# A change to a kernel

A Trainium2 kernel in Tile for eight cores. Each change is traced through the code before it is run; then its result is given, and at the end why.

## The inputs

From the reference program:

~~~python
kernel_name = 'mk_seq_postln_d1_jaxref_r8_88bb48'
~~~

The reference program's inputs, by name, type and shape, before any split over the cores:

~~~text
L0_attn_X: bfloat16 [8, 256, 256]
L0_attn_ln_g: bfloat16 [256]
L0_attn_ln_b: bfloat16 [256]
L0_attn_Wq: bfloat16 [256, 256]
L0_attn_bq: bfloat16 [256]
L0_attn_Wk: bfloat16 [256, 256]
L0_attn_bk: bfloat16 [256]
L0_attn_Wv: bfloat16 [256, 256]
L0_attn_bv: bfloat16 [256]
L0_attn_Wo: bfloat16 [256, 256]
L0_attn_bo: bfloat16 [256]
L0_ffn_gate_w: bfloat16 [64, 256]
L0_ffn_gate_up_proj: bfloat16 [64, 256, 192]
L0_ffn_down_proj: bfloat16 [64, 96, 256]
L0_ffn_shared_gate_w: bfloat16 [192, 256]
L0_ffn_shared_up_w: bfloat16 [192, 256]
L0_ffn_shared_down_w: bfloat16 [256, 192]
~~~

## The kernel

This version passes the check below.

~~~python
import numpy as np
import ml_dtypes
import concourse.bass as bass
from concourse import mybir
BF = mybir.dt.bfloat16
F32 = mybir.dt.float32
F16 = mybir.dt.float16
F32R = mybir.dt.float32r
ALU = mybir.AluOpType
ACTF = mybir.ActivationFunctionType
AX = mybir.AxisListType
CORES = ("core_a", "core_b", "hbm")
EPS = 1e-5
E, CAP, I = 64, 64, 96
EG = 8
def input_shard_spec():
    return {"L0_attn_X": (CORES, None, None), "L0_ffn_gate_up_proj": (CORES, None, None), "L0_ffn_down_proj": (CORES, None, None)}
def _consts():
    a = np.zeros((128, 520), np.float32)
    p = np.arange(128)[:, None]
    f = np.arange(128)[None, :]
    a[:, 0:128] = p == f
    a[:, 128:256] = 1.0
    a[:, 256:384] = np.where(f > p, -1e30, 0.0)
    a[:, 384:512] = np.where(f < p, -1e30, 0.0)
    q = np.arange(128)
    a[:, 512] = (q // 16) % 2 == 0
    a[:, 513] = (q // 16) % 2 == 1
    a[:, 514:516] = 0.25 * a[:, 512:514]
    a[:, 516] = q % 32 == 16
    a[:, 517] = q % 32 == 0
    c = np.zeros((128, 800), np.float32)
    c[:, 0:512] = np.tile(np.repeat(np.arange(64) + 1, 2), 4)[None, :]
    c[:, 512:640] = p < f
    c[:, 640:768] = (p % 8 == f % 8) & (p // 8 < f // 8)
    c[:, 768] = np.arange(128) // 2 + 1
    c[:, 769] = np.arange(128) % 2 == 0
    c[:, 770] = np.arange(128) % 2 == 1
    s = np.zeros((128, 2, 4, 64, 2), np.float32)
    for row in range(128):
        kind, el = (row % 32) // 16, row % 16
        s[row, el // 8, el % 8 // 2, :, el % 2] = -1.0 if kind else 2.0 * (np.arange(64) - 31)
    w = np.zeros((128, 15, 128), np.float32)
    w[:, 7] = p < f
    w[:, 8:] = 1.0
    return tuple(v.astype(ml_dtypes.bfloat16) for v in (a, c, s.reshape(128, 1024), w.reshape(128, 1920)))
def kernel(tc, ins, outs):
    nc = tc.nc
    out = outs[0]
    sp, act, dve, pool, pe = nc.sync, nc.scalar, nc.vector, nc.gpsimd, nc.tensor
    ca, cc_, cs_, cw_ = _consts()
    cadram = nc.inline_tensor(ca, name="kca")
    ccdram = nc.inline_tensor(cc_, name="kcc")
    csdram = nc.inline_tensor(cs_, name="kcs")
    cwdram = nc.inline_tensor(cw_, name="kcw")
    from contextlib import ExitStack
    with ExitStack() as st:
        sb = st.enter_context(tc.sbuf_pool(name="sb", bufs=1))
        pst = ExitStack()
        ps = pst.enter_context(tc.psum_pool(name="ps", bufs=1))
        st.enter_context(tc.manual_schedule())
        def T(shape, dt, name, **kw):
            return sb.tile(shape, dt, name=name, **kw)
        def PA(k, name):
            return ps.tile([128, 1024], F32, name=name, tag=f"A{k}")
        def PB(k, name):
            return ps.tile([128, 2, 512], F32, name=name, tag=f"B{k}")
        x = T([128, 2, 256], BF, "x")
        sp.dma_start(out=x[:], in_=ins["L0_attn_X"][0].rearrange("(i p) d -> p i d", p=128))
        ca_ = T([128, 520], BF, "ca")
        act.dma_start(out=ca_[:], in_=cadram[:, :])
        ident, ones, maskneg, maskT = (ca_[:, i * 128:(i + 1) * 128] for i in range(4))
        rows = T([1, 6, 256], BF, "rows")
        W = {n: T([128, 2, 256], F32R, n) for n in ("Wq", "Wk", "Wv", "Wo")}
        def ldrow(q, i, n):
            q.dma_start(out=rows[:, i, :], in_=ins["L0_attn_" + n][:].unsqueeze(0))
        def ldw(n):
            pool.dma_start(out=W[n][:], in_=ins["L0_attn_" + n][:, :].rearrange("(k p) d -> p k d", p=128))
        ldrow(act, 4, "bq")
        ldrow(act, 5, "bk")
        ldrow(sp, 0, "ln_g")
        ldrow(sp, 1, "ln_b")
        warm = T([128, 256], BF, "warm")
        dve.memset(warm[:], 1.0)
        pid = dve.partition_id()
        eps_w = T([1, 1], F32, "eps_w")
        dve.memset(eps_w[:], 0.0)
        act.activation(out=eps_w[:], in_=eps_w[:], func=ACTF.Sqrt)
        epsb = T([128, 1], F32, "epsb")
        dve.memset(epsb[:], EPS)
        ldrow(sp, 2, "bv")
        ldrow(sp, 3, "bo")
        gw = T([64, 256], BF, "gw")
        sp.dma_start(out=gw[:], in_=ins["L0_ffn_gate_w"][:, :])
        cst = T([128, 800], BF, "cst")
        sp.dma_start(out=cst[:], in_=ccdram[:, :])
        iota, U, Lmat = cst[:, 0:512], cst[:, 512:640], cst[:, 640:768]
        sg = T([96, 2, 256], BF, "sg")
        sp.dma_start(out=sg[:], in_=ins["L0_ffn_shared_gate_w"][:, :].rearrange("(k p) d -> p k d", p=96))
        su = T([96, 2, 256], BF, "su")
        sp.dma_start(out=su[:], in_=ins["L0_ffn_shared_up_w"][:, :].rearrange("(k p) d -> p k d", p=96))
        sd = T([128, 2, 192], BF, "sd")
        sp.dma_start(out=sd[:], in_=ins["L0_ffn_shared_down_w"][:, :].rearrange("(k p) d -> p k d", p=128))
        bob = T([128, 256], BF, "bob")
        sp.dma_start(out=bob[:], in_=ins["L0_attn_bo"][:].unsqueeze(0).to_broadcast([128, 256]))
        xb = T([128, 2, 256], F32R, "xb")
        wgu = T([128, 2 * EG * 192 + 32], BF, "wgu")
        for k in range(2):
            sp.dma_start(out=wgu[:, k * EG * 192:(k + 1) * EG * 192].rearrange("p (e f) -> p e f", e=EG),
                         in_=ins["L0_ffn_gate_up_proj"][:, k * 128:(k + 1) * 128, :].rearrange("e p f -> p e f"))
        wdn = T([96, EG, 256], BF, "wdn")
        sp.dma_start(out=wdn[:], in_=ins["L0_ffn_down_proj"][:, :, :].rearrange("e p f -> p e f"))
        ahead = T([128, 8, 128], BF, "ahead")
        pid_sp = sp.partition_id()
        sp.dma_start(out=ahead[:].rearrange("p t f -> p (t f)"), in_=cwdram[:, bass.ds(pid_sp * 128, 1024)])
        xall = T([128, 8, 2, 256], BF, "xall")
        mfull = T([128, 8, 128], BF, "mfull")
        mwall = T([128, 8, 16], BF, "mwall")
        wwall = T([128, 8, 18], BF, "wwall")
        shall = T([96, 8, 512], BF, "shall")
        eall = [T([128, 8, 256], BF, f"eall{q}") for q in range(4)]
        p8all = T([128, 8, 256], BF, "p8all")
        fin = [T([128, 8, 256], BF, f"fin{i}") for i in range(2)]
        pw = T([1, 1], F32, "pw")
        pool.memset(pw[:], 1.0)
        mhalf = T([128, 2], F32, "mhalf")
        pool.memset(mhalf[:], -0.5)
        ldw("Wq")
        ldw("Wk")
        ldw("Wv")
        cc = st.enter_context(tc.collective(replica_groups=[list(range(8))], shared_outs=[xall[:], mfull[:], mwall[:], wwall[:], shall[:], p8all[:], *(t[:] for t in eall), fin[0][:], fin[1][:]], sems=13))
        sem_x0, sem_x1, sem_c, sem_m, sem_w, sem_s, sem_p, *sem_ef = cc.sems
        sem_e, sem_f = sem_ef[:4], sem_ef[4:]
        def warmup(tile, n):
            for _ in range(n):
                pe.matmul(tile, lhsT=warm[:, 0:128], rhs=warm[:], start=True, stop=True)
        def rstd(mv, rs):
            pool.tensor_scalar(out=mv[:, 1::2], in0=mv[:, 1::2], scalar1=EPS, scalar2=None, op0=ALU.add)
            pool.tensor_tensor(out=rs, in0=mv[:, 1::2], in1=mhalf[:, 0:rs.shape[-1]], op=ALU.pow)
        def rstd_act(var, rs):
            act.activation(out=rs, in_=var, func=ACTF.Sqrt, bias=epsb[:])
            dve.reciprocal(out=rs, in_=rs)
        zt = []
        for k in range(2):
            zt.append(PA(k, f"zt{k}"))
        wu = PB(0, "wu")
        warmup(wu[:, 0, 0:256], 16)
        mv1 = T([128, 2, 2], F32, "mv1")
        rs1 = T([128, 2], F32, "rs1")
        z = [T([128, 256], F32R, f"z{i}") for i in range(2)]
        s6 = T([128, 2, 6], F32, "s6")
        for i in range(2):
            dve.bn_stats(out=s6[:, i], in_=x[:, i, :])
            dve.bn_aggr(out=mv1[:, i], in_=s6[:, i])
        kcol = T([128, 6], F32, "kcol")
        dve.tensor_copy(out=kcol[:], in_=ca_[:, 512:518])
        rstd_act(mv1[:, :, 1], rs1[:])
        idf = T([128, 128], F32R, "idf")
        act.copy(out=idf[:], in_=ident)
        act.activation(out=eps_w[:], in_=eps_w[:], func=ACTF.Exp)
        pcb = PB(1, "pc")
        pc = pcb[:, 0, :]
        cols = T([128, 12], F32, "cols")
        def rowcols(c, i):
            for k in range(2):
                pe.matmul(pc[:, c + k:c + k + 1], lhsT=rows[:, i, k * 128:(k + 1) * 128], rhs=ones[0:1, 0:1], start=True, stop=True)
        rowcols(0, 0)
        rowcols(2, 1)
        warmup(wu[:, 0, 0:256], 2)
        dve.tensor_scalar(out=z[0][:], in0=x[:, 0, :], scalar1=mv1[:, 0, 0:1], scalar2=rs1[:, 0:1], op0=ALU.subtract, op1=ALU.mult)
        dve.tensor_scalar(out=z[1][:], in0=x[:, 1, :], scalar1=mv1[:, 1, 0:1], scalar2=rs1[:, 1:2], op0=ALU.subtract, op1=ALU.mult)
        dve.tensor_copy(out=cols[:, 0:4], in_=pc[:, 0:4])
        xT = T([128, 2, 256], F32R, "xT")
        for i in range(2):
            for k in range(2):
                pe.transpose(zt[k][:, i * 128:(i + 1) * 128].bitcast(F32R), z[i][:, k * 128:(k + 1) * 128], idf[:])
        rowcols(4, 4)
        rowcols(6, 5)
        warmup(wu[:, 0, 0:256], 4)
        act.activation(out=xT[:, 0, :], in_=zt[0][:, 0:256], func=ACTF.Identity, scale=cols[:, 0:1], bias=cols[:, 2:3])
        dve.tensor_scalar(out=xT[:, 1, :], in0=zt[1][:, 0:256], scalar1=cols[:, 1:2], scalar2=cols[:, 3:4], op0=ALU.mult, op1=ALU.add)
        bocol = T([128, 2], F32, "bocol")
        xT0 = T([128, 2, 256], BF, "xT0")
        xps = zt[0][:, 512:768].bitcast(BF).rearrange("p (k t) -> p k t", k=2)
        for k in range(2):
            for i in range(2):
                pe.transpose(xps[:, k, i * 128:(i + 1) * 128], x[:, i, k * 128:(k + 1) * 128], ident)
        act.copy(out=xT0[:], in_=xps)
        biq = T([128, 2], F32, "biq")
        bik = T([128, 2, 2], F32, "bik")
        dve.tensor_scalar(out=biq[:], in0=pc[:, 4:6], scalar1=0.25, scalar2=None, op0=ALU.mult)
        for r in range(2):
            dve.tensor_scalar(out=bik[:, r], in0=pc[:, 6:8], scalar1=kcol[:, r:r + 1], scalar2=None, op0=ALU.mult)
        ldw("Wo")
        csel = T([128, 2, 4, 128], F32R, "csel")
        nmp = [T([128, 2, 128], BF, f"nmp{u}") for u in range(8)]
        for u in range(8):
            pool.memset(nmp[u][:], 0.0)
        QT = T([128, 2, 256], F32R, "QT")
        KT = [T([128, 256], F32R, f"KT{g}") for g in range(4)]
        P = [T([128, 4, 384], F16, f"P{g}") for g in range(4)]
        ntS = [T([128, 2, 128], BF, f"ntS{u}") for u in range(8)]
        va = T([128, 2, 16, 17], F16, "va")
        pool.memset(va[:, :, :, 16:17], 1.0)
        nA = iter(range(100))
        def nxtA(name):
            return PA(next(nA) % 2, name)
        def proj(G):
            pq, pk = PB(0, "pq"), PB(1, "pk")
            for t, n_ in ((pq, "Wq"), (pk, "Wk")):
                for k in range(2):
                    pe.matmul(t[:, 0, 0:256], lhsT=W[n_][:, k, 128 * G:128 * G + 128], rhs=xT[:, k, :], start=(k == 0), stop=(k == 1))
            return pq.rearrange("p a b -> p (a b)"), pk.rearrange("p a b -> p (a b)")
        def evq(pq, G):
            act.activation(out=QT[:, G, :], in_=pq[:, 0:256], func=ACTF.Identity, scale=0.25, bias=biq[:, G:G + 1])
        def evk(pk, G):
            for r in range(2):
                if G == 0:
                    dve.tensor_scalar(out=KT[2 * G + r][:], in0=pk[:, 0:256], scalar1=kcol[:, r:r + 1], scalar2=bik[:, r, G:G + 1], op0=ALU.mult, op1=ALU.add)
                else:
                    act.activation(out=KT[2 * G + r][:], in_=pk[:, 0:256], func=ACTF.Identity, scale=kcol[:, r:r + 1], bias=bik[:, r, G:G + 1])
        def diag(s):
            return s.rearrange("p (a b) -> p a b", b=128)[:, 0::2, :]
        def masks(s, m, stop, fill=0):
            for n in range(fill or 2):
                jj = n % 2
                pe.matmul(diag(s[:, jj * 512:jj * 512 + 384]), lhsT=ident, rhs=m.unsqueeze(1).to_broadcast([128, 2, 128]), start=fill > 0, stop=stop)
        def rows_of(u, jj):
            return slice(64 * (u % 2) + 32 * jj, 64 * (u % 2) + 32 * jj + 32)
        def p1mm(s, u, c):
            g = u // 2
            for jj in range(2):
                r = rows_of(u, jj)
                cs = slice(jj * 512 + 128 * c, jj * 512 + 128 + 256 * c)
                pe.matmul(s[:, cs], lhsT=QT[r, g // 2, c * 128:(c + 1) * 128], rhs=KT[g][r, 0:128 + 128 * c], start=(c == 0), stop=False)
        def p2mm(s, u, c):
            g = u // 2
            for jj in range(2):
                r = rows_of(u, jj)
                cs = slice(jj * 512 + 256 * c, jj * 512 + 256 + 128 * c)
                pe.matmul(s[:, cs], lhsT=KT[g][r, c * 128:(c + 1) * 128], rhs=QT[r, g // 2, 128 * c:256], start=(c == 0), stop=False)
        def heads2(s, lo, hi_):
            return s[:, 0:768].rearrange("p (a b) -> p a b", b=128)[:, lo // 128::4, :] if hi_ - lo == 128 else s[:, 128:896].rearrange("p (a b) -> p a b", b=256)[:, 0::2, :]
        def rowmax(s, u):
            nv = nmp[u][:].rearrange("p i (j c) -> p i j c", j=4)
            j = 2 * (u % 2)
            for i, (lo, hi_) in enumerate(((0, 128), (128, 384))):
                dve.tensor_reduce(out=nv[:, i, j:j + 2, 0:1], in_=heads2(s, lo, hi_), axis=AX.X, op=ALU.max, negate=True)
        sa, sb_ = {}, {}
        WoT = T([128, 2, 256], F32R, "WoT")
        xbT = T([128, 2, 256], F32R, "xbT")
        sdT = T([96, 2, 256], BF, "sdT")
        WG = T([128, 2, 64], F32R, "WG")
        def spare(s):
            return s.rearrange("p (a b) -> p a b", b=512)[:, :, 384:512]
        def side_in(h):
            for a in range(2):
                if h == 3:
                    pe.transpose(spare(sa[h])[:, a, 0:64].bitcast(F32R), gwc[:, a * 128:(a + 1) * 128], idf[0:64, 0:64])
                    continue
                pe.transpose(spare(sa[h])[:, a].bitcast(F32R), W["Wo"][:, a, (h - 5) * 128:(h - 4) * 128], idf[:])
        def side_out(h):
            if h == 3:
                dve.tensor_copy(out=gT[:], in_=spare(sa[h])[:, :, 0:64])
                return
            dve.tensor_copy(out=WoT[:, h - 5, :].rearrange("p (k d) -> p k d", k=2), in_=spare(sa[h]))
        def passes(first, second, fill=0):
            for u in second:
                if u != 6:
                    sb_[u] = PB(u // 7 if u > 4 else 1 - u % 2, "s2").rearrange("p a b -> p (a b)")
            for u in first:
                sa[u] = nxtA("s1")
                if fill:
                    masks(sa[u], maskneg, True, fill)
                if u in (3, 5, 6):
                    side_in(u)
            for c in range(2):
                for u in first:
                    p1mm(sa[u], u, c)
                for u in second:
                    p2mm(sb_[u], u, c)
            for u in second:
                submax(u)
            for u in first:
                masks(sa[u], maskneg, True)
            for u in second:
                masks(sb_[u], maskT, True)
            for u in first:
                rowmax(sa[u], u)
                if u in (3, 5, 6):
                    side_out(u)
        def maxT(u, tile, c=896):
            nt = tile[:, c:c + 128].bitcast(BF).rearrange("p (i q) -> p i q", i=2)
            for i in range(2):
                pe.transpose(nt[:, i, :], nmp[u][:, i, :], ident)
            return nt
        def maxcopy(u, nt):
            r = slice(64 * (u % 2), 64 * (u % 2) + 64)
            act.copy(out=ntS[u][r], in_=nt[r])
        def addmax(u, tile):
            maxcopy(u, maxT(u, tile))
        def submax(u):
            ss = sb_[u]
            for c in range(2):
                for jj in range(2):
                    r = rows_of(u, jj)
                    cs = slice(jj * 512 + 256 * c, jj * 512 + 256 + 128 * c)
                    pe.matmul(ss[:, cs], lhsT=ca_[r, 517:518].to_broadcast([32, 128]),
                              rhs=ntS[u][r].rearrange("p i q -> p (i q)")[:, 128 * c:256], start=False, stop=False)
        def expo(u):
            j = 2 * (u % 2)
            act.activation(out=P[u // 2][:, j:j + 2, :], in_=sb_[u].rearrange("p (a b) -> p a b", a=2)[:, :, 0:384], func=ACTF.Exp)
        def vproj():
            pv = PA(1, "pv")
            for i in range(2):
                pvi = pv[:, i * 512:i * 512 + 256]
                for k in range(2):
                    pe.matmul(pvi, lhsT=xT[:, k, i * 128:(i + 1) * 128], rhs=W["Wv"][:, k, :], start=(k == 0), stop=False)
                pe.matmul(pvi, lhsT=ones[0:1, :], rhs=rows[:, 2, :], start=False, stop=True)
            for k in range(2):
                pe.matmul(pv[:, 256 + k:257 + k], lhsT=rows[:, 3, k * 128:(k + 1) * 128], rhs=ones[0:1, 0:1], start=True, stop=True)
            act.copy(out=va[:, :, :, 0:16], in_=pv.rearrange("p (i f) -> p i f", i=2)[:, :, 0:256].rearrange("p i (h d) -> p i h d", d=16))
            act.copy(out=bocol[:], in_=pv[:, 256:258])
        def attv(pa, g, i):
            for j in range(4):
                h = 8 * (g // 2) + 2 * j + g % 2
                src = ((0, 0),) if i == 0 else ((1, 0), (2, 1))
                o_ = pa[:, i * 512 + h * 17:i * 512 + h * 17 + 17]
                for n, (c, kt) in enumerate(src):
                    pe.matmul(o_, lhsT=P[g][:, j, c * 128:(c + 1) * 128], rhs=va[:, kt, h, :], start=(n == 0), stop=(n == len(src) - 1))
        pq, pk = proj(0)
        evq(pq, 0)
        evk(pk, 0)
        gst = T([64, 6], F32, "gst")
        gmv = T([64, 2], F32, "gmv")
        gwc = T([64, 256], F32R, "gwc")
        gT = T([128, 2, 64], F32R, "gT")
        dve.bn_stats(out=gst[:], in_=gw[:])
        dve.bn_aggr(out=gmv[:], in_=gst[:])
        dve.tensor_scalar(out=gwc[:], in0=gw[:], scalar1=gmv[:, 0:1], scalar2=None, op0=ALU.subtract)
        vproj()
        passes([0], [])
        passes([1], [])
        pq, pk = proj(1)
        passes([2], [])
        evq(pq, 1)
        evk(pk, 1)
        nts = [maxT(u, pq, 896 - 128 * u) for u in range(2)]
        for u in range(2):
            maxcopy(u, nts[u])
        passes([3], [0])
        addmax(2, sb_[0])
        expo(0)
        parity = T([128, 2], F32, "parity")
        pool.tensor_copy(out=parity[:], in_=cst[:, 769:771])
        slotid = T([128, 1], F32, "slotid")
        pool.tensor_scalar(out=slotid[:], in0=cst[:, 768:769], scalar1=-32.0, scalar2=None, op0=ALU.add)
        sqb = T([128, 1], F32, "sqb")
        pool.tensor_scalar(out=sqb[:], in0=slotid[:], scalar1=slotid[:], scalar2=-1.0, op0=ALU.mult, op1=ALU.mult)
        pool.tensor_scalar(out=sqb[:], in0=sqb[:], scalar1=1.0, scalar2=None, op0=ALU.add)
        hz = T([96, 8, 64, 2], BF, "hz")
        pool.memset(hz[:], 0.0)
        pool.memset(wgu[:, 2 * EG * 192:], 0.0)
        for i in range(2):
            pool.tensor_tensor(out=xb[:, i, :], in0=x[:, i, :], in1=bob[:], op=ALU.add)
        for k in range(2):
            pool.tensor_scalar(out=xbT[:, k, :], in0=xT0[:, k, :], scalar1=bocol[:, k:k + 1], scalar2=None, op0=ALU.add)
        pool.dma_start(out=csel[:].rearrange("p a b c -> p (a b c)"), in_=csdram[:, :])
        for h in range(4, 8):
            passes([h], [h - 3])
            addmax(h - 1, sb_[h - 3])
            expo(h - 3)
        def attn_v(g, t=None):
            for i in range(2):
                attv(pat if t is None else t, g, i)
        passes([], [5])
        expo(5)
        sb_[6] = nxtA("s2")
        pat = nxtA("pa")
        addmax(7, pat)
        passes([], [6])
        expo(6)
        passes([], [7])
        expo(7)
        attn_v(0)
        attn_v(1)
        av = T([128, 2, 16, 16], F32R, "av")
        rc = T([128, 2, 16], F32, "rc")
        def normalise(t, hs):
            pa_ = t.rearrange("p (i f) -> p i f", i=2)[:, :, 0:272].rearrange("p i (h c) -> p i h c", c=17)[:, :, hs]
            n = pa_.shape[2]
            dve.reciprocal(out=rc[:, :, hs].unsqueeze(3), in_=pa_[:, :, :, 16:17])
            dve.tensor_tensor(out=av[:, :, hs, :], in0=pa_[:, :, :, 0:16], in1=rc[:, :, hs].unsqueeze(3).to_broadcast([128, 2, n, 16]), op=ALU.mult)
        normalise(pat, slice(0, 8))
        pat3 = PB(0, "pa3").rearrange("p a b -> p (a b)")
        attn_v(2, pat3)
        for _ in range(2):
            pe.matmul(pat3[:, 272:512], lhsT=warm[:, 0:128], rhs=warm[:, 0:240], start=True, stop=True)
        attn_v(3, pat3)
        wgp = PB(1, "wg")[:, 0, 0:128]
        for k in range(2):
            for m in range(2):
                pe.matmul(wgp[:, k * 64:(k + 1) * 64], lhsT=WoT[:, m, k * 128:(k + 1) * 128], rhs=gT[:, m, :], start=(m == 0), stop=(m == 1))
        normalise(pat3, slice(8, 16))
        dve.tensor_copy(out=WG[:].rearrange("p k e -> p (k e)"), in_=wgp)
        pst.close()
        ps = st.enter_context(tc.psum_pool(name="ps2", bufs=1, reuse_waits="tile"))
        def P1(tag, name):
            return ps.tile([128, 512], F32, name=name, tag=f"t{tag}")
        tiles = [P1(k, f"first{k}") for k in range(8)]
        aT = [T([128, 2, 128], F32R, f"aT{i}") for i in range(2)]
        ys = [T([128, 256], F32, f"ys{i}") for i in range(2)]
        hi = [T([128, 256], BF, f"hi{i}") for i in range(2)]
        mv2 = [T([128, 2], F32, f"mv2{i}") for i in range(2)]
        rs2 = [T([128, 1], F32, f"rs2{i}") for i in range(2)]
        s62 = T([128, 2, 6], F32, "s62")
        sgT = T([128, 2, 192], BF, "sgT")
        suT = T([128, 2, 192], BF, "suT")
        mx = T([128, 2, 8], F32, "mx")
        nmx = T([128, 2], F32, "nmx")
        msk = T([128, 8, 2, 8], BF, "msk")
        ex = T([128, 2, 64], F32, "ex")
        sm = T([128, 2], F32, "sm")
        mwx = T([128, 8, 18], BF, "mwx")
        pool.memset(mwx[:, :, 16:18], 0.0)
        po, at, lg = tiles[0:2], tiles[4:6], [t[:, 0:64] for t in tiles[6:8]]
        wtb = tiles[2][:].bitcast(BF)
        flat = "p k t -> p (k t)"
        for i in range(2):
            pe.matmul(po[i][:, 0:256], lhsT=idf[:], rhs=xb[:, i, :], start=True, stop=False)
        def fill(n):
            warmup(tiles[3][:, 256:512], n)
        fill(1)
        for i in range(2):
            for k in range(2):
                pe.transpose(at[i][:, k * 128:(k + 1) * 128].bitcast(F32R), av[:, i].rearrange("p h d -> p (h d)")[:, k * 128:(k + 1) * 128], idf[:])
        for i in range(2):
            for k in range(2):
                pe.matmul(lg[i], lhsT=xbT[:, k, i * 128:(i + 1) * 128], rhs=gT[:, k, :], start=(k == 0), stop=False)
        fill(1)
        act.copy(out=aT[0][:].rearrange(flat), in_=at[0][:, 0:256])
        dve.tensor_copy(out=aT[1][:].rearrange(flat), in_=at[1][:, 0:256])
        for i in range(2):
            for k in range(2):
                pe.matmul(po[i][:, 0:256], lhsT=aT[i][:, k, :], rhs=W["Wo"][:, k, :], start=False, stop=(k == 1))
            for k in range(2):
                pe.matmul(lg[i], lhsT=aT[i][:, k, :], rhs=WG[:, k, :], start=False, stop=(k == 1))
        for src, off in ((sg, 0), (su, 384)):
            for k in range(2):
                for m in range(2):
                    c = off + k * 192 + m * 96
                    pe.transpose(wtb[:, c:c + 96], src[:, m, k * 128:(k + 1) * 128], ident[0:96, 0:96])
        ce = "p (c e) -> p c e"
        def choose(i):
            dve.tensor_tensor(out=msk[:, :, i, :], in0=lg[i].rearrange(ce, e=8), in1=mx[:, i, 5:6].unsqueeze(2).to_broadcast([128, 8, 8]), op=ALU.is_ge)
        def stats(i):
            dve.bn_aggr(out=mv2[i][:], in_=s62[:, i])
            rstd(mv2[i], rs2[i][:])
        dve.bn_stats(out=s62[:, 0], in_=po[0][:, 0:256])
        dve.max(out=mx[:, 0, :], in_=lg[0])
        stats(0)
        choose(0)
        dve.max(out=mx[:, 1, :], in_=lg[1])
        dve.bn_stats(out=s62[:, 1], in_=po[1][:, 0:256])
        choose(1)
        stats(1)
        for i in range(2):
            act.copy(out=ys[i][:], in_=po[i][:, 0:256])
        act.copy(out=sgT[:].rearrange("p k m -> p (k m)"), in_=wtb[:, 0:384])
        act.copy(out=suT[:].rearrange("p k m -> p (k m)"), in_=wtb[:, 384:768])
        inc_m = cc.remote_dma_broadcast_einops(mwall[:], msk[:].rearrange("p c i e -> p c (i e)"), remote_sem=sem_m, rearrange="R p S f -> S p R f")
        inc_x = [None, None]
        def normed(i):
            dve.tensor_scalar(out=hi[i][:], in0=ys[i][:], scalar1=mv2[i][:, 0:1], scalar2=rs2[i][:], op0=ALU.subtract, op1=ALU.mult)
            inc_x[i] = cc.remote_dma_broadcast_einops(xall[:, :, i, :], hi[i][:], remote_sem=(sem_x0, sem_x1)[i], repeat="R p f -> S p R f")
        normed(0)
        sdps = tiles[6][:, 256:512].bitcast(BF).rearrange("p (a d) -> p a d", a=2)
        for a in range(2):
            for k in range(2):
                pe.transpose(sdps[0:96, a, k * 128:(k + 1) * 128], sd[:, k, a * 96:(a + 1) * 96], ident)
        fill(1)
        fill(4)
        normed(1)
        hT = T([128, 2, 256], BF, "hT")
        mskm = T([128, 2, 64], BF, "mskm")
        hAB = T([128, 2, 256], BF, "hAB")
        shAB = T([96, 2, 256], BF, "shAB")
        def turn(i):
            hTp = P1(4 + i, f"hTp{i}")[:].bitcast(BF)
            for k in range(2):
                pe.transpose(hTp[:, k * 128:(k + 1) * 128], hi[i][:, k * 128:(k + 1) * 128], ident)
            act.copy(out=hT[:, :, i * 128:(i + 1) * 128], in_=hTp[:, 0:256].rearrange("p (k t) -> p k t", k=2))
        def shared(i):
            for dst, wT in ((gu0, sgT), (gu1, suT)):
                for m in range(2):
                    for k in range(2):
                        c = i * 256 + m * 128
                        pe.matmul(dst[:, c:c + 128], lhsT=wT[:, k, m * 96:(m + 1) * 96], rhs=hT[:, k, i * 128:(i + 1) * 128], start=(k == 0), stop=(k == 1))
        turn(0)
        fill(2)
        def weights():
            dve.reciprocal(out=sm[:], in_=sm[:])
            dve.tensor_tensor(out=mwx[:, :, 0:16].rearrange("p c (i e) -> p i c e", e=8), in0=ex[:].rearrange("p i (c e) -> p i c e", e=8),
                              in1=sm[:].unsqueeze(2).unsqueeze(3).to_broadcast([128, 2, 8, 8]), op=ALU.mult)
            return cc.remote_dma_broadcast_einops(wwall[:], mwx[:], remote_sem=sem_w, rearrange="R p S f -> S p R f")
        shid = T([96, 512], BF, "shid")
        shg = T([96, 512], BF, "shg")
        cc.wait_inc(sem_m, inc_m, acquire=[mwall[:]])
        ma = mwall[:].rearrange("p r f -> p (r f)")
        tct = P1(2, "tct")
        pe.matmul(tct[:, 0:1], lhsT=ma, rhs=ones[:, 0:1], start=True, stop=True)
        tcs = T([128, 1], BF, "tcs")
        dve.tensor_copy(out=tcs[:], in_=tct[:, 0:1])
        dve.tensor_copy(out=mskm[:].rearrange("p i (c e) -> p c i e", e=8), in_=msk[:])
        inc_c = cc.remote_dma_broadcast_einops(mfull[:], mskm[:].rearrange("p i e -> p (i e)"), remote_sem=sem_c, repeat="R p f -> S p R f")
        for i in range(2):
            dve.tensor_scalar(out=nmx[:, i:i + 1], in0=mx[:, i, 0:1], scalar1=rs2[i][:], scalar2=-1.0, op0=ALU.mult, op1=ALU.mult)
        level = T([1, 1], mybir.dt.int32, "level")
        palt = P1(3, "palt")
        pal = palt[:, 0:128]
        pe.matmul(pal, lhsT=U, rhs=ma, start=True, stop=False)
        turn(1)
        for i in range(2):
            act.activation(out=ex[:, i, :], in_=lg[i], func=ACTF.Exp, bias=nmx[:, i:i + 1], scale=rs2[i][:], accum_out=sm[:, i:i + 1])
        slw = T([1, 1], F32, "slw")
        act.activation(out=slw[:], in_=pw[:], func=ACTF.Silu)
        pe.matmul(pal, lhsT=tcs[:].to_broadcast([128, 128]), rhs=Lmat, start=False, stop=True)
        before = tct[0:1, 8:16]
        pe.matmul(before, lhsT=tcs[:], rhs=Lmat[:, 72:80], start=True, stop=True)
        gu0 = P1(0, "gu0")[0:96]
        gu1 = P1(1, "gu1")[0:96]
        shared(0)
        shared(1)
        act.activation(out=shg[:], in_=gu0, func=ACTF.Silu)
        act.copy(out=sdT[:], in_=sdps[0:96])
        pall = T([128, 16, 8], BF, "pall")
        dve.scalar_tensor_tensor(out=pall[:].rearrange("p t e -> p (t e)"), in0=pal, scalar=1.0, in1=ma, op0=ALU.add, op1=ALU.mult)
        D = [None] * 16
        order = [0, 2, 4, 6, 8, 1, 3, 5, 7]
        rest = list(range(9, 16))
        flat_m = mfull[:].rearrange("p r f -> p (r f)")
        def tile_mask(t):
            return mfull[:, t // 2, t % 2 * 64:t % 2 * 64 + 64]
        far = [T([128, 64], F32, f"far{s}") for s in range(2)]
        def chosen(s):
            dve.tensor_scalar(out=far[s][:], in0=flat_m[:, bass.ds(pid * 64 + 512 * s, 64)], scalar1=-65.0, scalar2=34.0, op0=ALU.mult, op1=ALU.add)
        def positions(s, bank):
            bp = P1(bank, f"bp{s}")[:, 0:64]
            n = 8 * s + 8
            for t in range(n):
                pe.matmul(bp, lhsT=ones if t < 8 * s else ahead[:, 15 * s + 7 - t - 7 * s, :], rhs=tile_mask(t), start=(t == 0), stop=(t == n - 1))
            posk = T([128, 4, 2, 16], F32R, f"posk{s}")
            g4 = "p (t e) -> p t e"
            dve.scalar_tensor_tensor(out=posk[:, :, 0], in0=bp.rearrange(g4, t=4), scalar=66.0, in1=far[s][:].rearrange(g4, t=4), op0=ALU.min, op1=ALU.add)
            dve.tensor_tensor(out=posk[:, :, 1], in0=posk[:, :, 0].bitcast(F32), in1=posk[:, :, 0].bitcast(F32), op=ALU.mult)
            return posk
        def turned(s, posk, bank):
            ptp = P1(bank, f"ptp{s}")[:, 0:128]
            pe.transpose(ptp.bitcast(F32R), posk[:].rearrange("p t k e -> p (t k e)"), idf[:])
            posT = T([128, 128], F32R, f"posT{s}")
            if s:
                dve.tensor_copy(out=posT[:], in_=ptp)
            else:
                act.copy(out=posT[:], in_=ptp)
            return posT
        DT = [[[T([128, 2, 2, 128], BF, f"DT{s}{b}_{t}") for t in range(4)] for b in range(2)] for s in range(2)]
        def spread(s, b, posT, banks, which=(0, 1, 2, 3)):
            ts = {t: P1(k, f"dt{k}") for t, k in zip(which, banks)}
            for cp in range(2):
                for jj in range(2):
                    for t in which:
                        r = slice(32 * t, 32 * t + 32)
                        c = (2 * cp + jj) * 128
                        pe.matmul(ts[t][:, c:c + 128], lhsT=csel[r, cp, 2 * b + jj, :], rhs=posT[r, :], start=True, stop=True)
            for t in which:
                d = DT[s][b][t][:].rearrange("p c j t -> p (c j t)")
                if t % 2 == 0 and s == 0:
                    act.activation(out=d, in_=ts[t][:], func=ACTF.Relu, bias=sqb[:])
                else:
                    dve.tensor_scalar(out=d, in0=ts[t][:], scalar1=sqb[:], scalar2=0.0, op0=ALU.add, op1=ALU.max)
        def onehot(t):
            if D[t] is None:
                D[t] = T([128, 4, 64, 2], BF, f"D{t}")
            dve.tensor_tensor(out=D[t][:], in0=pall[:, t].rearrange("p (j h) -> p j h", h=2).unsqueeze(2).to_broadcast([128, 4, 64, 2]),
                              in1=iota.rearrange("p (j s h) -> p j s h", j=4, h=2), op=ALU.is_equal)
        gx = [P1(4 + k, f"gx{k}") for k in range(2)]
        def gather(t, first, last):
            for k in range(2):
                pe.matmul(gx[k][:], lhsT=xall[:, t // 2, t % 2, k * 128:(k + 1) * 128],
                          rhs=D[t][:].rearrange("p j s h -> p (j s h)"), start=first, stop=last)
        def slotw(t, b, first=False, last=False):
            for j in range(2):
                pe.matmul(bw[b][:, j, :], lhsT=D[t][:, 2 * b + j].rearrange("p s h -> p (s h)"), rhs=wwall[:, t // 2, t % 2 * 8 + 4 * b + 2 * j:t % 2 * 8 + 4 * b + 2 * j + 2],
                          start=first and j == 0, stop=last and j == 1)
        onehot(order[0])
        onehot(order[1])
        with nc.allow_low_precision(reason="whole numbers"):
            dve.tensor_reduce(out=level[:], in_=before, axis=AX.X, op=ALU.min)
        dve.tensor_scalar(out=mwx[0:1, :, 16:17], in0=level[:].unsqueeze(1).to_broadcast([1, 8, 1]), scalar1=64, scalar2=None, op0=ALU.min)
        for t in order[2:4]:
            onehot(t)
        inc_w = weights()
        onehot(order[4])
        cc.wait_inc(sem_x0, inc_x[0], acquire=[xall[:, :, 0, :]])
        for t in order[:5]:
            gather(t, t == order[0], False)
        for t in order[5:]:
            onehot(t)
        dve.tensor_tensor(out=shid[:], in0=shg[:], in1=gu1, op=ALU.mult)
        inc_s = cc.remote_dma_broadcast_einops(shall[:], shid[:], remote_sem=sem_s, repeat="R p f -> S p R f")
        cc.wait_inc(sem_x1, inc_x[1], acquire=[xall[:, :, 1, :]])
        gather(order[5], False, False)
        cc.wait_inc(sem_c, inc_c, acquire=[mfull[:]])
        cc.wait_inc(sem_w, inc_w, acquire=[wwall[:]])
        bw = [P1(t, f"bwp{t}")[:, 0:4].rearrange("p (j h) -> p j h", h=2) for t in (2, 7)]
        for b in range(2):
            slotw(order[0], b, True)
        gather(order[6], False, False)
        chosen(0)
        mine = "p (s r) d -> p s (r d)"
        dve.tensor_copy(out=hAB[:], in_=xall[:].rearrange("p r i d -> p r (i d)").rearrange(mine, s=2)[:, :, bass.ds(pid * 256, 256)])
        room8 = T([1, 1], mybir.dt.int32, "room8")
        with nc.allow_low_precision(reason="whole numbers"):
            dve.tensor_reduce(out=room8[:], in_=wwall[0:1, :, 16], axis=AX.X, op=ALU.min)
        gather(order[7], False, False)
        for t in rest:
            D[t] = T([128, 4, 64, 2], BF, f"D{t}")
        eng = (mybir.EngineType.PE, mybir.EngineType.DVE)
        fewest = nc.values_load(level[0:1, 0:1], engines=eng, min_val=0, max_val=1024,
                                skip_runtime_bounds_check_because="a count of tokens")
        with tc.If(fewest < 64, preferred_fallthrough_block=False) as cmp:
            for t in rest:
                onehot(t)
            for t in rest:
                gather(t, False, False)
            for t in rest:
                slotw(t, 0)
                slotw(t, 1)
        gather(order[8], False, True)
        for t in order[1:]:
            slotw(t, 0, last=t == order[8])
        gxs = [T([128, 2, 2, 2, 64], BF, f"gxs{b}") for b in range(2)]
        gxv = [gx[k][:].rearrange("p (j s h) -> p j h s", j=4, h=2) for k in range(2)]
        for b in range(2):
            act.copy(out=gxs[b][:, 0], in_=gxv[0][:, 2 * b:2 * b + 2])
            dve.tensor_copy(out=gxs[b][:, 1], in_=gxv[1][:, 2 * b:2 * b + 2])
        gps, ups = ([P1(((0, 1), (6, 3))[b][a], f"gu2{a}{b}")[0:128, 0:256].rearrange("p (e s) -> p e s", e=4) for b in range(2)] for a in range(2))
        def gateup(b):
            for off, dst in ((0, gps[b]), (96, ups[b])):
                for k in range(2):
                    for e in range(4):
                        c = (k * EG + 4 * b + e) * 192 + off
                        pe.matmul(dst[:, e, :], lhsT=wgu[:, c:c + 128], rhs=gxs[b][:, k, e // 2, e % 2, :], start=(k == e == 0), stop=(k == 1 and e == 3))
        sgm = T([96, 8, 64], BF, "sgm")
        eos = [T([128, 256], BF, f"eos{q}") for q in range(4)]
        inc_e = [None] * 4
        bws = [T([128, 2], F32, f"bws{b}") for b in range(2)]
        bwt = T([128, 4, 2], F32, "bwt")
        def hidden(b):
            act.activation(out=sgm[:, 4 * b:4 * b + 4, :], in_=gps[b][0:96], func=ACTF.Silu)
            for h in range(2):
                dve.tensor_tensor(out=hz[:, 4 * b + h:4 * b + 4:2, :, h], in0=sgm[:, 4 * b + h:4 * b + 4:2, :], in1=ups[b][0:96, h::2, :], op=ALU.mult)
        def slotw_sum(b):
            dve.tensor_tensor(out=bwt[:, 2 * b:2 * b + 2], in0=bw[b], in1=parity[:].unsqueeze(1).to_broadcast([128, 2, 2]), op=ALU.mult)
            dve.tensor_reduce(out=bws[b][:].unsqueeze(2), in_=bwt[:, 2 * b:2 * b + 2], axis=AX.X, op=ALU.add)
        def down(q):
            eo = P1(4 + q % 2, "eo")
            for h in range(2):
                e = 2 * q + h
                pe.matmul(eo[:, 0:256], lhsT=hz[:, e].rearrange("p s h -> p (s h)"), rhs=wdn[:, e, :], start=(h == 0), stop=(h == 1))
            w = bws[q // 2][:, q % 2:q % 2 + 1]
            if q % 2 == 0:
                act.activation(out=eos[q][:], in_=eo[:, 0:256], func=ACTF.Copy, scale=w)
            else:
                dve.tensor_scalar(out=eos[q][:], in0=eo[:, 0:256], scalar1=w, scalar2=None, op0=ALU.mult)
            inc_e[q] = cc.remote_dma_broadcast_einops(eall[q][:], eos[q][:], remote_sem=sem_e[q], repeat="R p f -> S p R f")
        gateup(0)
        slotw_sum(0)
        hidden(0)
        gateup(1)
        posk = positions(0, 0)
        hidden(1)
        down(0)
        down(1)
        cc.wait_inc(sem_s, inc_s, acquire=[shall[:]])
        dve.tensor_copy(out=shAB[:], in_=shall[:].rearrange(mine, s=2)[:, :, bass.ds(pid * 256, 256)])
        for t in order[1:]:
            slotw(t, 1, last=t == order[8])
        slotw_sum(1)
        posT = turned(0, posk, 1)
        d8 = P1(6, "d8")[:].bitcast(BF)[:, 0:512]
        for j in range(4):
            pe.transpose(d8[:, j * 128:(j + 1) * 128], D[8][:, j].rearrange("p s h -> p (s h)"), ident)
        d8T = T([128, 4, 128], BF, "d8T")
        act.copy(out=d8T[:].rearrange("p j t -> p (j t)"), in_=d8)
        down(2)
        down(3)
        acc = [None, None]
        def residual(s, start, stop):
            pe.matmul(acc[s], lhsT=ident, rhs=hAB[:, s, :], start=start, stop=stop)
        def shared_down(s, start):
            for m in range(2):
                pe.matmul(acc[s], lhsT=shAB[:, s, m * 128:(m + 1) * 128], rhs=sdT[:, m, :], start=start and m == 0, stop=False)
        def combine(s, q, last=False):
            for c in range(8):
                pe.matmul(acc[s], lhsT=DT[s][q // 2][c // 2][:, c % 2, q % 2, :], rhs=eall[q][:, c, :], start=False, stop=last and c == 7)
        bank3 = P1(3, "bank3")
        acc[1], p8 = bank3[:, 0:256], bank3[:, 256:512]
        shared_down(1, True)
        for q in range(4):
            cc.wait_inc(sem_e[q], inc_e[q], acquire=[eall[q][:]])
        more = nc.values_load(room8[0:1, 0:1], engines=eng, min_val=0, max_val=1024,
                              skip_runtime_bounds_check_because="a count of tokens")
        with tc.If(more < 64, preferred_fallthrough_block=False) as cmp:
            chosen(1)
            posB = turned(1, positions(1, 2), 2)
            for b in range(2):
                for t in range(4):
                    spread(1, b, posB, (2,), (t,))
            for q in range(4):
                combine(1, q)
        residual(1, False, True)
        spread(0, 0, posT, (0, 1, 6, 7))
        for j in range(4):
            pe.matmul(p8, lhsT=d8T[:, j, :], rhs=eos[j][:], start=(j == 0), stop=(j == 3))
        part = T([128, 256], BF, "part")
        act.copy(out=part[:], in_=p8)
        inc_p = cc.remote_dma_broadcast_einops(p8all[:], part[:], remote_sem=sem_p, repeat="R p f -> S p R f")
        acc[0] = P1(2, "acc0")[:, 0:256]
        residual(0, True, False)
        shared_down(0, False)
        spread(0, 1, posT, (0, 1, 4, 5))
        act.activation(out=slw[:], in_=pw[:], func=ACTF.Sqrt)
        o = [T([128, 256], BF, f"o{i}") for i in range(3)]
        mv3 = T([128, 3, 2], F32, "mv3")
        rs3 = T([128, 3], F32, "rs3")
        s63 = T([128, 3, 6], F32, "s63")
        inc_f = [None, None]
        def finish(i):
            dve.bn_stats(out=s63[:, i], in_=acc[i])
            dve.bn_aggr(out=mv3[:, i], in_=s63[:, i])
            if i:
                rstd(mv3[:, i], rs3[:, i:i + 1])
            else:
                act.activation(out=rs3[:, i:i + 1], in_=mv3[:, i, 1:2], func=ACTF.Sqrt, bias=epsb[:])
                dve.reciprocal(out=rs3[:, i:i + 1], in_=rs3[:, i:i + 1])
            dve.tensor_scalar(out=o[i][:], in0=acc[i], scalar1=mv3[:, i, 0:1], scalar2=rs3[:, i:i + 1], op0=ALU.subtract, op1=ALU.mult)
            if i < 2:
                inc_f[i] = cc.remote_dma_broadcast_einops(fin[i][:], o[i][:], remote_sem=sem_f[i], repeat="R p f -> S p R f")
        finish(1)
        for q in range(4):
            combine(0, q, q == 3)
        acc.append(P1(0, "acc8")[:, 0:256])
        pe.matmul(acc[2], lhsT=ident, rhs=xall[:, 4, 0, :], start=True, stop=False)
        for m in range(2):
            pe.matmul(acc[2], lhsT=shall[:, 4, m * 128:(m + 1) * 128], rhs=sdT[:, m, :], start=False, stop=False)
        cc.wait_inc(sem_p, inc_p, acquire=[p8all[:]])
        for r in range(8):
            pe.matmul(acc[2], lhsT=ident, rhs=p8all[:, r, :], start=False, stop=r == 7)
        finish(0)
        finish(2)
        act.copy(out=slw[:], in_=o[0][0:1, 0:1])
        tiles_out = out.rearrange("b (h p) d -> p (b h) d", p=128)
        cc.wait_inc(sem_f[1], inc_f[1], acquire=[fin[1][:]])
        act.dma_start(out=tiles_out[:, 9:16], in_=fin[1][:, 1:8])
        act.dma_start(out=out[4, 0:128, :], in_=o[2][:])
        cc.wait_inc(sem_f[0], inc_f[0], acquire=[fin[0][:]])
        sp.dma_start(out=tiles_out[:, 0:8], in_=fin[0][:])
~~~

## The check

Each version is built for the chip and then run in the instruction-level simulator with its race detector on. The run must end, and the outputs must be finite and agree with the reference within bounds. A version can fail by a data race, a semaphore race, a deadlock, NaN or inf, wrong values, a read of memory that it has not written, or a refusal by the build. The simulator fills memory that was never written with NaN and refuses most reads of bytes that still belong to an earlier tile. Tile gives a tile its slot at its first write; tiles of one tag take their slots in the order in which the code first writes them, while other ready work may be reordered; a deadlock over slots is found when the kernel is built. The race detector takes semaphore waits and drains, with what follows from them, as order. Queue order serves between TensorE's matmuls and transposes, except in the row-tile case below; on another engine it does not order a compute instruction's write after an earlier compute instruction's read, whatever the distance. It also counts as data races, when nothing orders them, two engines on one PSUM bank and 32-partition quadrant, reads included; two matmuls from different row tiles of one tiling mode into one bank and quadrant; and two Pool instructions in which different Q7 cores both read or both write the same 16 partitions, the cores being counted from each operand's start partition. A wait on an engine's compute instruction covers its earlier compute instructions. Most reads of SBUF or PSUM bytes last written under another tensor's name are refused, padding included.

## Change 1, to the kernel above

~~~diff
--- before.py
+++ after.py
@@ -284,7 +284,8 @@
             for u in first:
                 masks(sa[u], maskneg, True)
             for u in second:
-                masks(sb_[u], maskT, True)
+                if u > 4:
+                    masks(sb_[u], maskT, True)
             for u in first:
                 rowmax(sa[u], u)
                 if u in (3, 5, 6):
@@ -306,10 +307,14 @@
                     r = rows_of(u, jj)
                     cs = slice(jj * 512 + 256 * c, jj * 512 + 256 + 128 * c)
                     pe.matmul(ss[:, cs], lhsT=ca_[r, 517:518].to_broadcast([32, 128]),
-                              rhs=ntS[u][r].rearrange("p i q -> p (i q)")[:, 128 * c:256], start=False, stop=False)
+                              rhs=ntS[u][r].rearrange("p i q -> p (i q)")[:, 128 * c:256], start=False, stop=u < 5 and c == 1)
         def expo(u):
             j = 2 * (u % 2)
             act.activation(out=P[u // 2][:, j:j + 2, :], in_=sb_[u].rearrange("p (a b) -> p a b", a=2)[:, :, 0:384], func=ACTF.Exp)
+            if u < 5:
+                for n in range(2):
+                    d = P[u // 2][:, j + n, :].rearrange("p (a b) -> p a b", b=128)[:, 0::2, :]
+                    pool.affine_select(out=d, in_=d, pattern=[[0, 2], [1, 128]], compare_op=ALU.is_ge, fill=0.0, base=0, channel_multiplier=-1)
         def vproj():
             pv = PA(1, "pv")
             for i in range(2):
~~~

### Trace

1. The hunks, in order.
   - `passes`: `masks(sb_[u], maskT, True)` is kept only for u = 5, 6, 7. For u = 0..4, four PE matmuls per unit onto `sb_[u]` vanish or move off: one per jj bank, two in all, each covering columns 0:128 and 256:384.
   - `submax`: `stop` becomes true for u < 5 at c == 1, both jj.
   - `expo`: for u < 5, two Pool `affine_select` instructions run in place on `P[u//2][:, j+n]` (F16, SBUF), blocks 0 and 2 of 384 columns. There is no new tile, tag or semaphore.

2. Is the mask geometry the same? `p2mm` puts keys on partitions and queries on the free axis. c=0 writes columns 0:256 (key tile 0, queries 0..255), and c=1 writes 256:384 (key tile 1, queries 128..255). The diagonal blocks are therefore 0:128 and 256:384. The rearrange with b=128 gives [128,3,128], and `0::2` takes blocks 0 and 2. The affine value is 0·a + f − p, and `is_ge` keeps f ≥ p and fills 0 elsewhere. `maskT` put −1e30 where f < p, whose Exp is 0. Both keep the same set.

3. Which units are covered? `expo(0)` follows `passes([3],[0])`, and the h loop runs `expo(1)` to `expo(4)`. u=0: j=0, P[0] heads 0,1. u=1: j=2, P[0] heads 2,3. u=4: j=0, P[2] heads 0,1. Units 5, 6 and 7 keep their masks. The conditions `u > 4` and `u < 5` partition the eight exactly.

4. Can the unmasked Exp do damage? The subtracted maximum comes from `rowmax` on `sa[u]`, which still receives `maskneg`, so it is the causal maximum. A future key may exceed it, and F16 overflows near a difference of 11. Queries and keys come from a normalised x with a 0.25 scale; the weights' drawn size is left out. The select replaces rather than multiplies, so even an inf there would become 0 before `attv` reads it. Kept entries are ≤ 1 as before. The residual risk is a check on the intermediate write at large scores.

5. PSUM accumulation: at each jj bank, `start` at c=0 clears the bits, and c=1 overwrites 256:384. `submax` then adds to 0:256 and to 256:384. All 384 columns are written before `expo`. The closing flag now falls on the last matmul of each bank; the Trainium skill's PSUM page says `last_mm` acts like 0x0. The stopping matmuls of `masks` never wrote columns 128:256, yet `expo` read them. No value depends on the flag.

6. Row tiles: do two different ones now meet in one bank? `rows_of(u, jj)` gives one 32-row group per jj, and each jj has its own 512-column bank. For u=1, jj=0 uses rows 64:96 in both `p2mm` and `submax`. The next full-array write there is `addmax`'s transpose into columns 896:1024 of the same tile, a different tiling mode, as `masks` itself was after `submax`. The next unit on that B tag must wait for ACT's `expo` read, which waits for PE. No pair appears.

7. Transposes by `addmax(h-1, sb_[h-3])` clear bank bits, but only after the last `submax`, since `passes` has returned. No later accumulation goes to that tile.

8. Pool order and dependencies: the selects of u=0 precede `parity`, and those of u=1..4 follow the `csel` DMA start. Inputs of the Pool work between them (`x`, `xT0`, `bocol`, `bob`, `cst`) come from earlier instructions, none of which awaits P. Hence no cycle. `expo` (ACT) → select (Pool) → `attv` (PE) are tracked tile accesses and get semaphores. Middle block 128:256, written only by ACT, is also ordered before PE, directly or through Pool. Between the two selects of a unit, n differs, so bytes are disjoint, and all operands start at partition 0, so each core keeps its own 16 partitions.

9. Legality: Pool touches only SBUF here, with F16 in and out. The pattern [[0,2],[1,128]] matches the view [128,2,128]. The Trainium skill does not say anything on `affine_select` itself. The names `ALU.is_ge` and `pool` exist already. No SBUF is added.

10. Weighing: the mask moved after the Exp selects the same entries, every unit is masked once, and accumulation is complete. The riskiest access is Pool's in-place rewrite of P between ACT and PE; it is closed by the tile dependency on `lhsT=P[g][:, j, ...]`. Overflow at extreme scores remains possible but would be overwritten by `fill=0.0`. The forecast is a pass.

Verdict before the run: it passes the check (chance of passing: 86 in 100).

### Result

The version produced NaN or inf.

~~~text
concourse.bass_interp.WorkerFailure: Worker process crashed during simulation: 1 (exit code 1), 2 (exit code 1), 3 (exit code 1), 4 (exit code 1), 5 (exit code 1), 6 (exit code 1), 7 (exit code 1), 8 (exit code 1)
Worker 1 raised bass_rust.NonfiniteError: P0_266 has 51 nonfinite elements, 0.1556396484375%
(The other workers' errors are in this exception's `raised`, and on stderr.)
~~~

## Trying a fix

Step 4 found it: unmasked differences above 11 overflow F16. P0_266 is tile P0, and 51 is 0.1556% of 32768, the 128 × 2 × 128 view of one `affine_select`, whose fill comes too late. Scores of units 0 to 4 need an upper bound before `Exp`.

~~~diff
--- before.py
+++ after.py
@@ -310,4 +310,7 @@
                               rhs=ntS[u][r].rearrange("p i q -> p (i q)")[:, 128 * c:256], start=False, stop=u < 5 and c == 1)
         def expo(u):
+            if u < 5:
+                sv = sb_[u].rearrange("p (a b) -> p a b", a=2)[:, :, 0:384]
+                dve.tensor_scalar(out=sv, in0=sv, scalar1=8.0, scalar2=None, op0=ALU.min)
             j = 2 * (u % 2)
             act.activation(out=P[u // 2][:, j:j + 2, :], in_=sb_[u].rearrange("p (a b) -> p a b", a=2)[:, :, 0:384], func=ACTF.Exp)
~~~

The clamp holds every Exp result of units 0 to 4 near 2981 or below, finite in F16 whatever the scores. Kept entries lie at or just above zero at most, bfloat16 rounding of the maximum included, so they stay unchanged. The new VectorE access shares banks with PE and ACT; tile dependencies order it after `submax` and `addmax` and before `Exp`. No memory is added. What remains is a second fault in the select itself. Chance of passing: 88 in 100.

The patched version passed the check.

The pass confirms that bounding the scores before `Exp` removes the nonfinite values, and that the select then gives results within bounds; the patched version was not run on a chip. It cures the fault and keeps the change; the fill still overwrites every clamped future entry, so the clamp serves the finite intermediate and not the outputs. The price is a VectorE pass between `submax` and `Exp` for units 0 to 4. That pass also covers columns 128:256, all causal; clamping the two diagonal blocks alone should do (not run).

## Why change 1 failed

The check's "NaN or inf" reaches values on the way, as the message shows by naming an SBUF tile and not an output. Before the change, `masks(sb_[u], maskT, True)` added −1e30 ahead of Exp, so a future key gave 0 whatever its score.

On a chip the `fill=0.0` should replace every such entry before `attv` reads it, so likely only the checker objects (not run).

The trace in hindsight. Step 4 went wrong in the weighing. It closed the overflow because "an inf there would become 0 before `attv` reads it", and left "a check on the intermediate write" as a residual risk, while the stated check lists NaN or inf as a failure without limiting it to the outputs. Step 10 repeated the dismissal. "Kept entries are ≤ 1" is also not exact, since `nmp` holds the maximum rounded to BF, but that has no part in the failure.

The printed code already showed the danger: `P` is declared F16, `expo` writes it unmasked, and `in_=d` reads it back before any fill. The normalised x and the 0.25 scale were offered as reassurance, but neither bounds a difference of scores; the learned projections stand between. The patched version supplies that bound in `scalar1=8.0`.

Step 1 also miscounts: `for n in range(fill or 2)` with fill=0 issues two matmuls per unit, not four. The geometry of step 2, the coverage of step 3 and the accumulation of step 5 hold on recount.

To carry over. When a causal mask moves from before an Exp to after it, check whether Exp of a masked score less the subtracted maximum stays finite in the output dtype. If it does not, a check on intermediates can see inf even though a later fill replaces it.
